# A change to a kernel

A Trainium2 kernel in raw Bass. Each change is traced through the code before it is run; then its result is given, and at the end why.

## The inputs

From the reference program:

~~~python
kernel_name = 'mk_conv_preact_d4_conv_nchw256_e988b3'
~~~

The reference program's inputs, by name, type and shape:

~~~text
x: float32 [4, 256, 64, 64]
L0_conv_conv_w: float32 [256, 256]
L0_conv_bn1_g: float32 [256]
L0_conv_bn1_b: float32 [256]
L0_conv_bn1_m: float32 [256]
L0_conv_bn1_v: float32 [256]
L0_conv_dw_w: float32 [256, 1, 3, 3]
L0_conv_dw_b: float32 [256]
L0_conv_dwbn_g: float32 [256]
L0_conv_dwbn_b: float32 [256]
L0_conv_dwbn_m: float32 [256]
L0_conv_dwbn_v: float32 [256]
L0_conv_off_w: float32 [72, 256]
L0_conv_off_b: float32 [72]
L0_conv_mask_w: float32 [36, 256]
L0_conv_mask_b: float32 [36]
L0_conv_inproj_w: float32 [256, 256]
L0_conv_inproj_b: float32 [256]
L0_conv_outproj_w: float32 [256, 256]
L0_conv_outproj_b: float32 [256]
L0_conv_bn2_g: float32 [256]
L0_conv_bn2_b: float32 [256]
L0_conv_bn2_m: float32 [256]
L0_conv_bn2_v: float32 [256]
L0_conv_se_down_w: float32 [64, 256]
L0_conv_se_down_b: float32 [64]
L0_conv_se_up_w: float32 [256, 64]
L0_conv_se_up_b: float32 [256]
L0_conv_fc1_w: float32 [1024, 256]
L0_conv_fc1_b: float32 [1024]
L0_conv_fc2_w: float32 [256, 1024]
L0_conv_fc2_b: float32 [256]
L1_conv_base_kernel: float32 [8, 32, 32, 3, 3]
L1_conv_ap_w1: float32 [64, 256]
L1_conv_ap_b1: float32 [64]
L1_conv_ap_w2: float32 [8, 64]
L1_conv_ap_b2: float32 [8]
L1_conv_meta_w1: float32 [64, 256]
L1_conv_meta_b1: float32 [64]
L1_conv_meta_w2: float32 [256, 64]
L1_conv_meta_b2: float32 [256]
L2_conv_w_qkv: float32 [1536, 256]
L2_conv_w_out: float32 [256, 512]
L2_conv_b_out: float32 [256]
L2_conv_gamma: float32 [256]
L2_conv_beta: float32 [256]
L3_conv_w_hw: float32 [64, 4, 3, 3]
L3_conv_b_hw: float32 [64]
L3_conv_s_hw: float32 []
L3_conv_w_w: float32 [64, 4, 1, 11]
L3_conv_b_w: float32 [64]
L3_conv_s_w: float32 []
L3_conv_w_h: float32 [64, 4, 11, 1]
L3_conv_b_h: float32 [64]
L3_conv_s_h: float32 []
~~~

## The kernel

This version passes the check below. Parts that the changes do not touch are left out, as marked.

~~~python
from contextlib import ExitStack
import concourse.bass as bass
from concourse import mybir
ALU = mybir.AluOpType
ACT = mybir.ActivationFunctionType
AX_X = mybir.AxisListType.X
F32 = mybir.dt.float32
F16 = mybir.dt.float16
U32 = mybir.dt.uint32
B, C, H, W = 4, 256, 64, 64
P = 128
KC = C // P
HW = H * W
CHUNK = 512
ROWS = CHUNK // W
CHUNKS = HW // CHUNK
PAIRS = CHUNKS // 2
SUBS = CHUNK // P
TILES = HW // P
G, K2 = 4, 9
GC = C // G
PTS = G * K2
CORNERS = 4
DIL = 6
FC = 4 * C // P
HEADS, DH = 8, 64
HID = HEADS * DH
KH = HID // P
CG = 32
# ... lines 30 to 37 left out
HALFP = HW // 2
# ... lines 39 to 48 left out
START = 2
OBUFS = 3
HALF = TILES // 2
# ... lines 52 to 76 left out
R_SIZE = R_ME2 + C
Q_Q, Q_K, Q_V, Q_O = 0, KC * HID, 2 * KC * HID, 3 * KC * HID
Q_SIZE = Q_O + KH * C
WA_SIZE = R_SIZE + KC * K2 * P
WB_SIZE = Q_SIZE + 3 * 1024 + 512
assert A_SIZE <= WA_SIZE and F_SIZE <= WB_SIZE
class Own:
    def __init__(self, eng, sem):
        self.eng, self.sem, self.n, self.at, self.k = eng, sem, 0, 0, 0
    def enter(self, it, per):
        self.at, self.per, self.k = it * per, per, 0
# ... lines 88 to 90 left out
        self.at, self.k = 0, 0
    def link(self, ins):
        self.k += 1
        ins.then_inc(self.sem, 1)
        self.eng.wait_ge(self.sem, self.at + (self.n + self.k))
    def settle(self):
        self.n, self.k = self.n + self.k, 0
def network_kernel(nc, x, par, wa, wr, wf, wq, w3, out):
    ctx = ExitStack()
    with ctx:
# ... lines 101 to 105 left out
        def sem(name):
            if name not in sems:
                sems[name] = ctx.enter_context(nc.semaphore(name))
            return sems[name]
# ... lines 110 to 118 left out
        wa_sb = sb("wa_sb", [P, WA_SIZE])
# ... lines 120 to 125 left out
        img1 = sb("img1", [P, KC * HW])
        img2 = sb("img2", [P, IMG2])
        cb = sb("cb", [P, 4 * 1024])
        stats = sb("stats", [P, KC * CHUNKS * 6])
        ostats = sb("ostats", [P, KC * B * CHUNKS * 6])
        sm = sb("sm", [P, 504])
        PS = ctx.enter_context(nc.psum_tensor("PS", [P, 8, 512], F32))
        wps = PS[:, 7, 0:PTS * CORNERS]
        def v(name, k=None, rows=P):
            a, w = COL[name]
            return params[0:rows, a:a + w] if k is None else params[0:rows, a + k:a + k + 1]
# ... lines 137 to 149 left out
        a_hid, m_hid, ang, sin_c, cos_c, mod = small(1), small(1), small(2), small(2), small(2), small(2)
# ... lines 151 to 164 left out
        def terms(b, half):
            if b == 0:
                n = HALF * PTS
                slots = [img1[:, TILES * 3 * PTS + j * n:TILES * 3 * PTS + (j + 1) * n] for j in range(8)]
                at = TILES * 3 * PTS + 8 * n
# ... lines 170 to 178 left out
        i2 = [img2[:, j * 1024:(j + 1) * 1024] for j in range(9)]
        def seg(t, start, n):
            return t[:, bass.ds(start, n)]
        def chunk_of(t, k, c):
            return seg(t, c * CHUNK + k * HW, CHUNK)
        def padded(k, c, dy, dx):
            return seg(img2, c * (ROWS * YPITCH) + (k * YPLANE + dy * YPITCH + dx), ROWS * YPITCH)\
                .rearrange("p (r x) -> p r x", x=YPITCH)[:, :, 0:W]
# ... lines 187 to 195 left out
        wa_end = wa_sb[:, L3_TAPS * P:].bitcast(F16)
# ... lines 197 to 201 left out
        def pair_rows(s, j, form, part, d, dx):
            pitch, top, left = PAD_FORM[form]
            return seg(pads[j][form][part], s * (PAIR_ROWS * pitch) + ((top + d) * pitch + left + dx), PAIR_ROWS * pitch)\
                .rearrange("p (r x) -> p r x", x=pitch)[:, :, 0:W]
        def interior(form, late=0):
            pitch, top, left = PAD_FORM[form]
            at = (top + late) * pitch + left
            return padf[form][:, at:at + H // 2 * pitch].rearrange("p (r x) -> p r x", x=pitch)[:, :, 0:W]
# ... lines 210 to 213 left out
        def rows(ap):
            return ap.rearrange("p (r x) -> p r x", x=W)
        def wseg(region, a, n):
            return region[:, a:a + n]
        x_img = x.rearrange("b (k p) h w -> b p k (h w)", p=P)
        out_img = out.rearrange("b (k p) h w -> b p k (h w)", p=P)
        def done(eng, name, n):
# ... lines 221 to 226 stand in the diff
        store_sems = [f"{name}{h}" for name in ("y_stored", "t_stored", "o_stored") for h in range(2)] \
            + ["d_stored", "q_stored"]
        block = ctx.enter_context(nc.Block())
        ENG = ("sp", "pe", "act", "dve")
        class Barrier:
            def __init__(self, eng, me):
                self.eng, self.me, self.n = eng, me, 0
            def __call__(self):
                self.n += 1
                if self.me == "sp":
                    self.eng.sem_inc(sem("sp_phase"), 1)
                else:
                    self.eng.drain().then_inc(sem(self.me + "_phase"), 1)
                for e in ENG:
                    if e != self.me:
                        self.eng.wait_ge(sem(e + "_phase"), self.n)
        plan = [("A", 0, None)] + [("A", b, 0) for b in range(1, B)] + [("REST", None, 0)]
        for k in range(1, B):
            plan += [("F", k - 1, k), ("L1", k - 1, k), ("L2", k - 1, k)] + [("REST", None, k)] * (k < B - 1)
# ... lines 246 to 259 stand in the diff
                self.share = len(self.left)
            def give(self, part_of=1, whole=1):
                for _ in range(min(len(self.left), -(-self.share * part_of // whole))):
                    self.unit(*self.left.pop(0))
# ... lines 264 to 266 left out
            def ended(self, part, gi, turns=PAIRS):
                self.apart = True
                if gi is not None:
                    self.taken[gi] = self.taken.get(gi, 0) + TURNS[part] * turns
# ... lines 271 to 277 left out
            def rest(self, eng, gi, after=None):
                first = self.taken.get(gi, 0)
                if first < TILES:
                    with eng.Fori(0, TILES - first) as i:
                        for g in range(G):
                            self.unit(gi, i + first, g, 0)
                        if after:
                            after(gi, i + first, 1)
                self.taken[gi] = TILES
        @block.gpsimd
        def _(pool):
            def unit(b, t, g, stage, at):
                pool.wait_ge(sem("ring_free"), t * G + (b * TILES * G + g + 1))
                pool.sem_inc(sem("unit_begun"), 1)
# ... lines 292 to 297 left out
            def quad(b, i, last):
                for stage in range(2):
                    pool.wait_ge(sem("idx_staged"), i * 2 + (b * TILES // 2 + stage + 1))
                    for h in range(2):
                        t = i * 4 + (2 * stage + h)
                        for g in range(G):
                            if h == 1 and g == G - 1 and not (last and stage == 1):
                                pool.wait_ge(sem("ring_free"), t * G + (b * TILES * G + g + 1))
                                nc.gpsimd.tensor_copy(idx_stage[:, 1 - stage, :], seg(idx[:, b % 2, :], t * PTS + PTS, 2 * PTS))\
                                    .then_inc(sem("idx_staged"), 1)
                            unit(b, t, g, stage, h * PTS)
            for b in range(B):
# ... lines 310 to 316 left out
                first = 0
                if b == 0:
                    first = HALF // 4 - 1
                    with pool.Fori(0, first) as i:
                        quad(b, i, False)
                    pool.wait_ge(sem("idx_loaded"), 16)
                with pool.Fori(0, TILES // 4 - 1 - first) as i:
                    quad(b, i + first, False)
                quad(b, TILES // 4 - 1, True)
        @block.sync
        def _(sp):
            for name in two_deep:
                sp.sem_inc(sem(name), START)
            for name in ("cS", "cQT"):
                sp.sem_inc(sem(name), 1)
            sp.sem_inc(sem("ring_free"), G)
            barrier = Barrier(sp, "sp")
            loads = {"wa": 0, "wb": 0}
            def store_sums(b, first, n):
                for j in range(n):
                    t = first + j
# ... lines 338 to 343 left out
            def load_weights(b, half):
                part = slice(half * HALF * PTS * CORNERS, (half + 1) * HALF * PTS * CORNERS)
                sp.dma_start(wt[:, part], w_dram[b][:, part]).then_inc(sem(f"wt_loaded{half}"), 16)
# ... lines 347 to 349 left out
            def chunks(part, gi, body, last_body=None, sums_first=False):
                def turn(i, run, streaming=True):
                    if not sums_first:
                        run(i)
                    if gi is not None and streaming:
                        store_sums(gi, i * TURNS[part] + stream.taken.get(gi, 0), TURNS[part])
                    if sums_first:
                        run(i)
                turns = PAIRS - 1 if last_body else PAIRS
                with sp.Fori(0, turns) as i:
                    turn(i, body)
                if last_body:
                    turn(turns, last_body, part != "L2b")
                stream.ended(part, gi, turns if part == "L2b" else PAIRS)
            def A(b, gi):
                if b == 0:
                    sp.dma_start(params[:], par).then_inc(sem("par_loaded"), 16)
                for k in range(KC):
                    sp.dma_start(img1[:, k * HW:(k + 1) * HW], x_img[b][:, k, :]).then_inc(sem(f"x_loaded{k}"), 16)
# ... lines 369 to 373 left out
                if b == 0:
                    sp.wait_ge(sem("zeros"), 1)
                    pieces = [(t, first, slot) for t in tab for slot in range(2) for first in (slot * HW, slot * HW + W // 2)]
                    for (t, first, slot), name in zip(pieces, store_sems + ["pads_stored"] * (len(pieces) - len(store_sems))):
# ... lines 378 to 418 left out
                sp.dma_start(idx_dram[b], img1[:, 0:TILES * PTS].bitcast(U32)).then_inc(sem("w_stored"), 16)
# ... lines 420 to 425 left out
            def F(b, gi):
# ... lines 427 to 461 left out
            def L1(b, gi):
# ... lines 463 to 521 left out
            def L3():
# ... lines 523 to 531 left out
                def store(b, q, first, n):
                    for par in range(2):
                        dst = out[b][q * SC:(q + 1) * SC].rearrange("c (r two) x -> two c r x", two=2)[par]
                        src = x3[b % 2][par * SC:(par + 1) * SC, q * HALFP + first * W:q * HALFP + (first + n) * W]
                        sp.dma_start(dst[:, first:first + n, :], rows(src)).then_inc(sem(f"out_stored{q}"), 16)
# ... lines 537 to 576 left out
        def _(pe):
            barrier = Barrier(pe, "pe")
            count = {"wa": 0, "wb": 0, "gn": 0}
            def mm(o, l, r, start, stop, **kw):
                return nc.tensor.matmul(o, l, r, start=start, stop=stop, **kw)
# ... lines 582 to 584 left out
            def group_average():
                count["gn"] += 1
                pe.wait_ge(sem("gn_moments"), count["gn"])
                mm(PS[:, 6, 0:4], v("gavg"), ms, True, True).then_inc(sem("gn_grouped"), 1)
            def loop(body):
                with pe.Fori(0, PAIRS) as i:
                    body(i)
            def A(b):
                loaded("wa")
                conv = wseg(wa_sb, A_CONV, 512)
                inp, om = wseg(wa_sb, A_INP, 512), wseg(wa_sb, A_OM, 6 * PTS)
# ... lines 596 to 599 left out
                for oc in range(KC):
                    for k in range(KC):
                        last = mm(PS[:, 6, oc:oc + 1], conv[:, k * C + oc * P:k * C + (oc + 1) * P], gn_t[:, k:k + 1],
# ... lines 603 to 605 left out
                def a1(i):
                    for h in range(2):
                        n, c = i * 2 + (b * CHUNKS + h), i * 2 + h
                        room(pe, "aZ", n)
                        for oc in range(KC):
                            for k in range(KC):
                                last = mm(PS[:, 2 * h + oc, :], conv[:, k * C + oc * P:k * C + (oc + 1) * P],
                                          chunk_of(img1, k, c), k == 0, k == KC - 1)
                        last.then_inc(sem("aC"), 1)
# ... lines 615 to 624 stand in the diff
                        last.then_inc(sem("aX"), 1)
                loop(a1)
                barrier()
                def depthwise(c, h):
                    for tap in range(K2):
                        last = mm(rows(PS[:, 2 * h, :]), wseg(wa_sb, A_DW + tap * P, P),
                                  padded(0, c, tap // 3, tap % 3), tap == 0, tap == K2 - 1)
                    last.then_inc(sem("dD"), 1)
                def a2(i, last_pair=False):
                    for h in range(2):
                        n, c = i * 2 + (b * CHUNKS + h), i * 2 + h
                        if not last_pair:
                            done(pe, "dZ", n)
                            depthwise(c + 2, h)
                        done(pe, "dT", n)
                        room(pe, "dE", n)
                        for s in range(SUBS):
                            for k in range(KC):
                                last = mm(PS[:, 4 + h, s * 3 * PTS:(s + 1) * 3 * PTS],
# ... lines 644 to 653 left out
            def F(b):
                loaded("wb")
                outp, fc1, fc2 = wseg(wb_sb, F_OUT, 512), wseg(wb_sb, F_FC1, KC * 4 * C), wseg(wb_sb, F_FC2, FC * C)
                def f1(i):
                    for h in range(2):
                        n, m = i * 2 + (b * CHUNKS + h), i + b * PAIRS
                        pe.wait_ge(sem(f"fD{h}"), m * 16 + 16)
                        room(pe, "fC", n)
                        for k in range(KC):
                            for s in range(SUBS):
                                last = nc.tensor.transpose(PS[:, 2 * h + k, s * P:(s + 1) * P],
                                                           i2[h][:, s * C + k * P:s * C + (k + 1) * P], v("ident"))
                        last.then_inc(sem("fT"), 1)
# ... lines 667 to 676 stand in the diff
                barrier()
                pe.wait_ge(sem("se_mean"), b + 1)
                for k in range(KC):
                    last = mm(PS[0:64, 7, 0:1], wseg(wb_sb, F_DOWN, KC * 64)[:, k * 64:(k + 1) * 64], xmean[:, k:k + 1],
# ... lines 681 to 683 left out
                for oc in range(KC):
                    last = mm(PS[:, 6, oc:oc + 1], wb_sb[0:64, F_UP + oc * P:F_UP + (oc + 1) * P], s_hid[0:64, 0:1], True, True)
                last.then_inc(sem("se_products"), 1)
                pe.wait_ge(sem("se_gate"), b + 1)
                for hc in range(FC):
                    for k in range(KC):
                        last = mm(PS[:, 5, hc:hc + 1], fc1[:, k * 4 * C + hc * P:k * 4 * C + (hc + 1) * P], s_gc[:, k:k + 1],
# ... lines 691 to 693 left out
                def f2(i):
                    for h in range(2):
                        n, c = i * 2 + (b * CHUNKS + h), i * 2 + h
                        def up(q):
                            room(pe, "gB", n * 4 + q)
                            for j in range(2):
                                for k in range(KC):
                                    at = k * 4 * C + (2 * q + j) * P
                                    last = mm(PS[:, 2 * (q % 2) + j, :], fc1[:, at:at + P], chunk_of(img1, k, c),
                                              k == 0, k == KC - 1)
                            last.then_inc(sem("gH"), 1)
# ... lines 705 to 716 stand in the diff
                        up(1)
                        down(0)
                        up(2)
                        down(1)
# ... lines 721 to 723 left out
                loop(f2)
                barrier()
            def L1(b):
# ... lines 727 to 729 left out
                for j, at in enumerate((R_AP1, R_ME1)):
                    for k in range(KC):
                        last = mm(PS[0:64, 6, j:j + 1], wa_sb[:, at + k * 64:at + (k + 1) * 64], pooled[:, k:k + 1],
# ... lines 733 to 735 left out
                for j, (at, hid) in enumerate(((R_AP2, a_hid), (R_ME2, m_hid))):
                    for oc in range(KC):
                        last = mm(PS[:, 5, 2 * j + oc:2 * j + oc + 1], wa_sb[0:64, at + oc * P:at + (oc + 1) * P], hid[0:64, :],
# ... lines 739 to 741 left out
                def l1(i):
                    for h in range(2):
                        n, c = i * 2 + (b * CHUNKS + h), i * 2 + h
                        room(pe, "lX", n)
                        for k in range(KC):
                            for tap in range(K2):
                                at = R_SIZE + (k * K2 + tap) * P
# ... lines 749 to 755 stand in the diff
                group_average()
                barrier()
                wq_, wk_ = wseg(wb_sb, Q_Q, KC * HID), wseg(wb_sb, Q_K, KC * HID)
                wv_, wo_ = wseg(wb_sb, Q_V, KC * HID), wseg(wb_sb, Q_O, KH * C)
                kx = wseg(wb_sb, Q_SIZE, 1024)
                kxt, bd, mt = wseg(wb_sb, Q_SIZE + 1024, 1024), wseg(wb_sb, Q_SIZE + 3072, 512), wseg(wb_sb, Q_SIZE + 2048, 1024)
                E_, QS = img2[:, 2048:4096], img2[:, 4096:6144]
                def keys(n, h, first=False):
                    pe.wait_ge(sem("cXN"), n + 1)
                    if not first:
                        pe.wait_ge(sem("cQs"), n * 2)
                    for half in range(2):
                        for m in (2 * half, 2 * half + 1):
                            for k in range(KC):
                                last = mm(PS[:, m, :], wk_[:, k * HID + m * P:k * HID + (m + 1) * P],
                                          i2[h][:, k * CHUNK:(k + 1) * CHUNK], k == 0, k == KC - 1)
                        last.then_inc(sem("cK"), 1)
                def la(i, last_pair=False):
                    for h in range(2):
                        n = i * 2 + (b * CHUNKS + h)
                        xn = i2[h]
# ... lines 777 to 779 left out
                        for s in range(SUBS):
                            for k in range(KC):
                                last = nc.tensor.transpose(PS[:, s // 2, (s % 2) * C + k * P:(s % 2) * C + (k + 1) * P],
                                                           xn[:, k * CHUNK + s * P:k * CHUNK + (s + 1) * P], v("ident"))
                        last.then_inc(sem("cX"), 1)
                        for half in range(2):
# ... lines 786 to 789 left out
                                pe.wait_ge(sem("cXT"), n + 1)
                            for s in (2 * half, 2 * half + 1):
                                for k in range(KC):
                                    last = mm(PS[:, (s + 2) % 4, :], xn[:, k * CHUNK + s * P:k * CHUNK + (s + 1) * P],
# ... lines 794 to 802 stand in the diff
                            done(pe, "cET", n * 4 + s)
                            if s == 0:
                                pe.wait_ge(sem("cS"), n + 1)
                            et = i2[8][:, (s % 2) * 512:(s % 2 + 1) * 512]
                            for m in range(KH):
                                last = mm(PS[:, 4 + m // 2, (m % 2) * C:(m % 2 + 1) * C], et[:, m * P:(m + 1) * P],
                                          cb[:, s * C:(s + 1) * C],
                                          s == 0 and m % 2 == 0, s == SUBS - 1, skip_group_check=True)
# ... lines 811 to 819 left out
                        for half in range(2):
                            if not final:
                                pe.wait_ge(sem("cE"), n * 2 + (3 + half))
                            for m in (2 * half, 2 * half + 1):
                                for s in range(SUBS):
                                    last = nc.tensor.transpose(PS[:, m, s * P:(s + 1) * P],
                                                               QS[:, s * HID + m * P:s * HID + (m + 1) * P], v("ident"))
                            last.then_inc(sem("cQT"), 1)
                keys(b * CHUNKS, 0, first=True)
# ... lines 829 to 833 left out
                for k in range(KC):
                    for m in range(KH):
# ... lines 836 to 862 left out
            def L3():
                flat = PS[:].rearrange("p a n -> p (a n)")
                def average(b):
                    pe.wait_ge(sem("e_moments"), b + 1)
                    mm(PS[:, 7, 0:2 * SETS], v("gavg2"), e_ms, True, True).then_inc(sem("e_grouped"), 1)
# ... lines 868 to 898 left out
        def _(act):
            barrier = Barrier(act, "act")
            count = {"gn": 0}
            def A_(o, i, f, **kw):
                return nc.scalar.activation(o, i, f, **kw)
            def loop(func, body):
                nc.scalar.preload_act_table(func)
                with act.Fori(0, PAIRS) as i:
                    body(i)
# ... lines 908 to 911 left out
            def A(b):
# ... lines 913 to 976 left out
            def F(b):
# ... lines 978 to 1007 left out
            def L1(b):
# ... lines 1009 to 1022 left out
                for k in range(KC):
                    last = A_(img2[:, k * YPLANE:(k + 1) * YPLANE].rearrange("p (r x) -> p r x", x=YPITCH)[:, 1:H + 1, 1:W + 1],
                              rows(img1[:, k * HW:(k + 1) * HW]), ACT.Identity, bias=gn_t[:, k:k + 1], scale=gn_s[:, k:k + 1])
                barrier()
                barrier()
            def L2(b):
                deviation()
                barrier()
                E_, QS, QC = img2[:, 2048:4096], img2[:, 4096:6144], img2[:, 6144:8192]
                def normalised(c, h):
                    for k in range(KC):
                        last = A_(i2[h][:, k * CHUNK:(k + 1) * CHUNK], chunk_of(img1, k, c), ACT.Identity,
                                  bias=gn_t[:, k:k + 1], scale=gn_s[:, k:k + 1])
                    last.then_inc(sem("cXN"), 1)
                def exponentials(n):
                    act.wait_ge(sem("cS"), n + 1)
                    for half in range(2):
                        act.wait_ge(sem("cM"), n * 2 + (1 + half))
                        A_(kalpha[:, 2 * half:2 * half + 2], kdif[:, 2 * half:2 * half + 2], ACT.Exp)
                        for m in (2 * half, 2 * half + 1):
                            last = A_(E_[:, m * CHUNK:(m + 1) * CHUNK], PS[:, m, :], ACT.Exp, bias=kneg[:, m:m + 1],
                                      accum_out=esum[:, m:m + 1])
                        last.then_inc(sem("cE"), 1)
                def la(i, last_pair=False):
                    for h in range(2):
                        n, c = i * 2 + (b * CHUNKS + h), i * 2 + h
                        act.wait_ge(sem("cX"), n + 1)
                        A_(cb[:, 0:SUBS * C], PS[:, 0:2, :].rearrange("p a n -> p (a n)"), ACT.Copy).then_inc(sem("cXT"), 1)
# ... lines 1051 to 1057 stand in the diff
                        if not last_pair:
                            normalised(c + 2, h)
                        if not (last_pair and h == 1):
                            exponentials(n + 1)
                        act.wait_ge(sem("q_stored"), n * 16 + 16)
                        for half in range(2):
                            act.wait_ge(sem("cQT"), n * 2 + (2 + half))
                            A_(QC[:, half * 1024:(half + 1) * 1024], PS[:, 2 * half:2 * half + 2, :].rearrange("p m n -> p (m n)"),
                               ACT.Copy).then_inc(sem("cQC"), 1)
# ... lines 1067 to 1076 left out
                A_(kxt, PS[:, 0:2, :].rearrange("p m n -> p (m n)"), ACT.Copy).then_inc(sem("kxt_ready"), 1)
                act.wait_ge(sem("ctx_products"), b * 3 + 3)
                A_(mt, PS[:, 3:5, :].rearrange("p m n -> p (m n)"), ACT.Copy)
                barrier()
                def lb(i):
                    for h in range(2):
                        n, m_, c = i * 2 + (b * CHUNKS + h), i + b * PAIRS, i * 2 + h
                        done(act, "bP", n)
# ... lines 1085 to 1093 left out
            def L3():
# ... lines 1095 to 1097 left out
                def scaled(b):
                    for q in range(SETS):
                        m = b * SETS + q
                        act.wait_ge(sem(f"e_o{m % OBUFS}"), 16 * (m // OBUFS + 1))
                        at = q % 2 * KC + q // 2
                        A_(obuf[m % OBUFS], obuf[m % OBUFS], ACT.Identity, bias=obn4[:, SETS + at:SETS + at + 1], scale=obn4[:, at:at + 1])\
                            .then_inc(sem("eB"), 1)
                def normalised(b):
# ... lines 1106 to 1108 left out
                    for form in range(3):
# ... lines 1110 to 1119 left out
                        A_(pads[b % 2][form][0], padf[form], ACT.Copy).then_inc(sem("eP"), 1)
# ... lines 1121 to 1137 left out
        def _(dve):
# ... lines 1139 to 1146 left out
            def unit(b, t, g, j):
                if g == 0:
                    if stream.apart:
                        vec.tensor_copy(wps, seg(wt, t * (PTS * CORNERS), PTS * CORNERS)).then_inc(sem("wt_moved"), 1)
                        dve.wait_ge(sem("wt_moved"), t + (b * TILES + 1))
                    else:
                        dve.sem_inc(sem("wt_moved"), 1)
# ... lines 1154 to 1171 left out
            def chunks(part, gi, per, body, last_body=None, sums_first=False):
                if gi is not None:
                    weights_for(gi, part != "F1")
                turns = PAIRS - 1 if last_body else PAIRS
                own.settle()
                with dve.Fori(0, turns) as i:
                    own.enter(i, per)
                    stream.begin(part, gi, i)
                    if sums_first:
                        stream.finish()
                    body(i)
                    stream.finish()
                own.leave(turns)
                if last_body:
                    stream.begin(part, None if part == "L2b" else gi, turns)
                    last_body(turns)
                    stream.finish()
                stream.ended(part, gi, turns if part == "L2b" else PAIRS)
# ... lines 1190 to 1247 left out
            def A(b, gi):
# ... lines 1249 to 1255 left out
                moments_from(stats)
# ... lines 1257 to 1260 left out
                for k in range(KC):
                    w_ = wa_sb[:, A_CONV + k * C:A_CONV + (k + 1) * C]
# ... lines 1263 to 1265 left out
                def a1(i):
                    for h in range(2):
                        n = i * 2 + (b * CHUNKS + h)
                        stream.give(1, 4)
                        done(dve, "aZ", n)
                        leaky(ych[h], ych[h]).then_inc(sem("aY"), 1)
                    for h in range(2):
                        n, m = i * 2 + (b * CHUNKS + h), i + b * PAIRS
# ... lines 1274 to 1280 stand in the diff
                barrier()
                OM = img1[:, 0:TILES * 3 * PTS]
                def depthwise(i, streaming=True):
                    for tap in range(K2):
                        w_ = v("dw_taps", tap)
                        for h in range(2):
                            acc, src = rows(dwacc[h]), padded(1, i * 2 + h, tap // 3, tap % 3)
                            if tap == 0:
# ... lines 1289 to 1291 left out
                        if tap < K2 - 1:
                            link(last)
                        if streaming and tap % 4 == 3:
                            stream.give(1, 16)
                    last.then_inc(sem("dW"), 1)
                def a2(i, last_pair=False):
                    for h in range(2):
                        n = i * 2 + (b * CHUNKS + h)
                        done(dve, "dZ", n)
# ... lines 1301 to 1304 left out
                    for h in range(2):
                        n, c = i * 2 + (b * CHUNKS + h), i * 2 + h
                        done(dve, "dO", n)
                        vec.tensor_tensor(seg(OM, c * (SUBS * 3 * PTS), SUBS * 3 * PTS).rearrange("p (s c) -> p s c", s=SUBS),
# ... lines 1309 to 1312 left out
                def index(half):
# ... lines 1314 to 1320 left out
                    part = slice(t0 * PTS, (t0 + n) * PTS)
# ... lines 1322 to 1350 left out
                    if b == 0:
                        if half == 1:
                            dve.wait_ge(sem("idx_made"), 2)
                            dve.sem_inc(sem("idx_loaded"), 16)
# ... lines 1355 to 1372 left out
                if b == 0:
# ... lines 1374 to 1387 left out
                    for j in range(2):
                        dve.sem_inc(sem(f"wt_loaded{j}"), 16)
                    barrier()
                    return
                chunks("A2", gi, K2 - 1, a2, lambda i: a2(i, True))
# ... lines 1393 to 1395 left out
            def F(b, gi):
                loaded("wb")
                def f1(i):
                    for h in range(2):
                        n, m, c = i * 2 + (b * CHUNKS + h), i + b * PAIRS, i * 2 + h
                        if h == 0:
                            stream.give(1, 2)
# ... lines 1403 to 1409 stand in the diff
                        last.then_inc(sem("fR"), 1)
                        stream.give(1, 4)
                chunks("F1", gi, 0, f1, sums_first=b == B - 1)
                if b == B - 1:
# ... lines 1414 to 1432 left out
                for k in range(KC):
                    w_ = wb_sb[:, F_FC1 + k * 4 * C:F_FC1 + (k + 1) * 4 * C]
# ... lines 1435 to 1437 left out
                def f2(i):
                    for h in range(2):
                        n, m, c = i * 2 + (b * CHUNKS + h), i + b * PAIRS, i * 2 + h
                        for q in range(4):
                            done(dve, "gZ", n * 4 + q)
                            room(dve, "gD", n * 4 + q)
                            for j in range(2):
                                half = slice(j * CHUNK, (j + 1) * CHUNK)
                                last = vec.scalar_tensor_tensor(out=i2[6 + q % 2][:, half], in0=PS[:, 2 * (q % 2) + j, :],
                                                                scalar=fb[:, 2 * q + j:2 * q + j + 1],
                                                                in1=i2[4 + q % 2][:, half], op0=ALU.add, op1=ALU.max)
                            last.then_inc(sem("gB"), 1)
                            stream.give(1, 8)
# ... lines 1451 to 1457 stand in the diff
                        dve.wait_ge(sem(f"gXl{h}"), m * 16 + 16)
                        for oc in range(KC):
                            last = vec.tensor_tensor(chunk_of(img1, oc, c), i2[8][:, oc * CHUNK:(oc + 1) * CHUNK],
                                                     i2[2 + h][:, oc * CHUNK:(oc + 1) * CHUNK], ALU.add)
                        last.then_inc(sem("gX"), 1)
                        done(dve, "gX", n)
                        for k in range(KC):
                            vec.bn_stats(seg(stats, c * 6 + k * 48, 6), chunk_of(img1, k, c))
                chunks("F2", gi, 2, f2)
                barrier()
            def L1(b, gi):
                clear_borders()
                moments_from(stats)
# ... lines 1471 to 1483 left out
                link(vec.tensor_scalar(mod, mz, 1.0, None, ALU.add))
                link(vec.reciprocal(mod, mod))
# ... lines 1486 to 1512 left out
                acc = cb[:, KC * K2 * K2:KC * K2 * (K2 + CG)].rearrange("p (k t o) -> p k t o", k=KC, t=K2)
                prod = cb[:, KC * K2 * (K2 + CG):KC * K2 * (K2 + 2 * CG)].rearrange("p (k t o) -> p k t o", k=KC, t=K2)
                base = wseg(wa_sb, R_BASE, KC * K2 * CG).rearrange("p (k t o) -> p k t o", k=KC, t=K2)
                lt4 = lt.rearrange("p (k t o) -> p k t o", k=KC, t=K2)
                for n in range(K2):
                    dst = acc if n == 0 else prod
                    for k in range(KC):
                        last = vec.tensor_tensor(dst[:, k], base[:, k, n, :].unsqueeze(1).to_broadcast([P, K2, CG]),
                                                 cf[:, n, k * K2:(k + 1) * K2].unsqueeze(2).to_broadcast([P, K2, CG]), ALU.mult)
# ... lines 1522 to 1524 left out
                for q in range(P // CG):
                    r_ = slice(q * CG, (q + 1) * CG)
# ... lines 1527 to 1529 left out
                def l1(i):
                    for h in range(2):
                        n, c = i * 2 + (b * CHUNKS + h), i * 2 + h
                        stream.give(1, 4)
                        done(dve, "lC", n)
                        for k in range(KC):
                            last = vec.scalar_tensor_tensor(out=chunk_of(img1, k, c), in0=PS[:, 2 * h + k, :], scalar=mod[:, k:k + 1],
                                                            in1=chunk_of(img1, k, c), op0=ALU.mult, op1=ALU.add)
                        last.then_inc(sem("lX"), 1)
                        done(dve, "lX", n)
# ... lines 1540 to 1546 stand in the diff
                bd = wseg(wb_sb, Q_SIZE + 3072, 512)
                loaded("wb")
                vec.memset(kmax, -3.0e38)
                vec.memset(ksum, 0.0)
                vec.memset(kx, 0.0)
                vec.memset(bd, 0.0)
                moments_from(stats)
                barrier()
                QS = img2[:, 4096:6144]
                def maximum(n):
                    for half in range(2):
                        s2 = slice(2 * half, 2 * half + 2)
# ... lines 1559 to 1566 left out
                def la(i, last_pair=False):
                    for h in range(2):
# ... lines 1569 to 1582 left out
                        for s in range(SUBS):
                            part = slice(s * HEADS, (s + 1) * HEADS)
# ... lines 1585 to 1628 left out
            def quantise():
                loaded("wa")
                at = 0
# ... lines 1632 to 1639 left out
            def L3():
# ... lines 1641 to 1688 left out
                def finish(b, half, form):
                    for i in range(2):
                        k = b * 12 + half * 6 + form * 2 + i
                        dve.wait_ge(sem("eC"), k + 1)
                        at = (form + 1) * HALFP + (half * 2 + i) * CHUNK
# ... lines 1694 to 1730 left out
def _lay_out(i):
# ... lines 1732 to 1768 left out
    tap = np.arange(K2)
# ... lines 1770 to 1822 left out
~~~

## The check

Each version is built for the chip and then run in the instruction-level simulator with its race detector on. The run must end, and the outputs must be finite and agree with the reference within bounds. A version can fail by a data race, a semaphore race, a deadlock, NaN or inf, wrong values, a read of memory that it has not written, or a refusal by the build. The simulator fills memory that was never written with NaN and refuses most reads of bytes that still belong to an earlier tile.

## Change 1, to the kernel above

~~~diff
--- before.py
+++ after.py
@@ -221,6 +221,8 @@
             eng.wait_ge(sem(name), n + (START + 1))
         def room(eng, name, n):
             eng.wait_ge(sem(name), n + 1)
+        def packed(n):
+            return START + (B - 1) * CHUNKS + n
         two_deep = ["aZ", "aY", "aC", "aP", "aX", "aXE", "dZ", "dT", "dD", "dO", "dE",
                     "fT", "fC", "fO", "fR", "gH", "gZ", "gB", "gD", "gX", "lC", "lX",
                     "cKs", "cET", "cQC", "bP", "bO", "bS"]
@@ -246,14 +248,22 @@
         plan += [("F", B - 1, B - 1), ("L1", B - 1, None), ("L2", B - 1, None), ("L3", None, None)]
         TURNS = {"A1": 1, "A2": 1, "F1": 1, "F2": 2, "L1": 2, "L2a": 2, "L2b": 1,
                  "L1 last": 1}
-        APART = ("A2", "L1", "L1 last", "L2b")
+        APART = ("A1", "A2", "F1", "F2", "L1", "L1 last", "L2a", "L2b")
+        def turned_bank(b, s):
+            return 6 + (s % 2 if b == B - 1 else 0)
+        def deep(phase, b):
+            return b == (0 if phase == "A" else B - 1)
+        def pair(phase, b, h):
+            return 6 if h and deep(phase, b) else 4
+        def emptied(eng, name, phase, b, n):
+            eng.wait_ge(sem(name), n + (1 if deep(phase, b) else START))
         class Stream:
             def __init__(self, unit, turned=None):
                 self.unit, self.turned, self.taken, self.left = unit, turned, {}, []
                 self.apart = True
             def begin(self, part, gi, i):
                 self.left = []
-                self.apart = part in APART
+                self.apart = part in APART and not (part == "F1" and gi == B - 1)
                 if gi is not None:
                     n = TURNS[part]
                     self.left = [(gi, i * n + (self.taken.get(gi, 0) + j), g, j) for j in range(n) for g in range(G)]
@@ -615,10 +625,10 @@
                     for h in range(2):
                         n = i * 2 + (b * CHUNKS + h)
                         done(pe, "aY", n)
-                        room(pe, "aXE", n)
+                        emptied(pe, "aXE", "A", b, n)
                         for s in range(SUBS):
                             for k in range(KC):
-                                last = mm(PS[:, 4 + 2 * h + s // 2, (s % 2) * C:(s % 2 + 1) * C],
+                                last = mm(PS[:, pair("A", b, h) + s // 2, (s % 2) * C:(s % 2 + 1) * C],
                                           ych[h][:, k * CHUNK:(k + 1) * CHUNK].rearrange("p (x s) -> p s x", s=SUBS)[:, s, :],
                                           inp[:, k * C:(k + 1) * C],
                                           k == 0, k == KC - 1)
@@ -667,10 +677,10 @@
                     for h in range(2):
                         n = i * 2 + (b * CHUNKS + h)
                         done(pe, "fC", n)
-                        room(pe, "fR", n)
+                        emptied(pe, "fR", "F", b, n)
                         for oc in range(KC):
                             for k in range(KC):
-                                last = mm(PS[:, 4 + 2 * h + oc, :], outp[:, k * C + oc * P:k * C + (oc + 1) * P],
+                                last = mm(PS[:, pair("F", b, h) + oc, :], outp[:, k * C + oc * P:k * C + (oc + 1) * P],
                                           i2[4 + h][:, k * CHUNK:(k + 1) * CHUNK], k == 0, k == KC - 1)
                         last.then_inc(sem("fO"), 1)
                 loop(f1)
@@ -705,12 +715,12 @@
                         def down(q):
                             done(pe, "gB", n * 4 + q)
                             if q == 0:
-                                room(pe, "gX", n)
+                                emptied(pe, "gX", "F", b, n)
                             hb = i2[6 + q % 2]
                             for j in range(2):
                                 for oc in range(KC):
                                     at = (2 * q + j) * C + oc * P
-                                    last = mm(PS[:, 4 + 2 * h + oc, :], fc2[:, at:at + P], hb[:, j * CHUNK:(j + 1) * CHUNK],
+                                    last = mm(PS[:, pair("F", b, h) + oc, :], fc2[:, at:at + P], hb[:, j * CHUNK:(j + 1) * CHUNK],
                                               q == 0 and j == 0, q == 3 and j == 1)
                             last.then_inc(sem("gD"), 1)
                         up(0)
@@ -749,7 +759,25 @@
                                 last = mm(PS[:, 2 * h + k, :].rearrange("p (r x) -> p r x", x=W), wseg(wa_sb, at, P),
                                           padded(k, c, tap // 3, tap % 3), tap == 0, tap == K2 - 1)
                         last.then_inc(sem("lC"), 1)
-                loop(l1)
+                def l1_packed(quad, k):
+                    if quad:
+                        pe.wait_ge(sem("lX"), packed(k + 1))
+                    for tap in range(K2):
+                        for j in range(4):
+                            for r in range(4):
+                                to = (r + j) % 4
+                                at = R_SIZE + (k * K2 + tap) * P + r * CG
+                                rs, os_ = slice(r * CG, (r + 1) * CG), slice(to * CG, (to + 1) * CG)
+                                last = mm(rows(PS[os_, 2 * j + k, :]), wa_sb[rs, at:at + CG],
+                                          padded(k, quad * 4 + j, tap // 3, tap % 3)[rs], tap == 0, tap == K2 - 1,
+                                          tile_position=(r * CG, to * CG), skip_group_check=True)
+                    last.then_inc(sem("lC"), 1)
+                if b < B - 1:
+                    loop(l1)
+                else:
+                    for quad in range(2):
+                        for k in range(KC):
+                            l1_packed(quad, k)
                 barrier()
             def L2(b):
                 loaded("wb")
@@ -794,9 +822,9 @@
                                               wq_[:, k * HID:(k + 1) * HID], k == 0, k == KC - 1)
                             last.then_inc(sem("cQ"), 1)
                         def turn_(s):
-                            pe.wait_ge(sem("cET"), n * 4 + (s + 1))
+                            pe.wait_ge(sem("cET"), n * 4 + (s + (1 if b == B - 1 else START)))
                             for m in range(KH):
-                                last = nc.tensor.transpose(PS[:, 6 + s % 2, m * P:(m + 1) * P],
+                                last = nc.tensor.transpose(PS[:, turned_bank(b, s), m * P:(m + 1) * P],
                                                            E_[:, m * CHUNK + s * P:m * CHUNK + (s + 1) * P], v("ident"))
                             last.then_inc(sem("cTT"), 1)
                         def product(s):
@@ -1051,7 +1079,7 @@
                         for s in range(SUBS):
                             act.wait_ge(sem("cTT"), n * 4 + (s + 1))
                             room(act, "cKs", n * 4 + s)
-                            A_(i2[8][:, (s % 2) * 512:(s % 2 + 1) * 512], PS[:, 6 + s % 2, :], ACT.Copy).then_inc(sem("cET"), 1)
+                            A_(i2[8][:, (s % 2) * 512:(s % 2 + 1) * 512], PS[:, turned_bank(b, s), :], ACT.Copy).then_inc(sem("cET"), 1)
                             if s < 2:
                                 act.wait_ge(sem("cQs"), n * 2 + (1 + s))
                                 A_(QS[:, s * 1024:(s + 1) * 1024], QS[:, s * 1024:(s + 1) * 1024], ACT.Exp).then_inc(sem("cQe"), 1)
@@ -1274,7 +1302,7 @@
                         done(dve, "aX", n)
                         dve.wait_ge(sem(f"t_stored{h}"), m * (16 * TAB_STORES) + 16)
                         vec.tensor_tensor(xpt[h].rearrange("p (s c) -> p s c", s=SUBS),
-                                          PS[:, 4 + 2 * h:6 + 2 * h, :].rearrange("p a (s c) -> p (a s) c", s=2),
+                                          PS[:, pair("A", b, h):pair("A", b, h) + 2, :].rearrange("p a (s c) -> p (a s) c", s=2),
                                           v("inproj_row").unsqueeze(1).to_broadcast([P, SUBS, C]), ALU.add)\
                             .then_inc(sem("aXE"), 1)
                 chunks("A1", gi, 0, a1)
@@ -1403,7 +1431,7 @@
                         done(dve, "fO", n)
                         dve.wait_ge(sem(f"fY{h}"), m * 16 + 16)
                         for oc in range(KC):
-                            last = vec.scalar_tensor_tensor(out=chunk_of(img1, oc, c), in0=PS[:, 4 + 2 * h + oc, :],
+                            last = vec.scalar_tensor_tensor(out=chunk_of(img1, oc, c), in0=PS[:, pair("F", b, h) + oc, :],
                                                             scalar=v("outproj_b", oc),
                                                             in1=i2[2 + h][:, oc * CHUNK:(oc + 1) * CHUNK],
                                                             op0=ALU.add, op1=ALU.add)
@@ -1451,7 +1479,7 @@
                         done(dve, "gD", n * 4 + 3)
                         dve.wait_ge(sem(f"gYl{h}"), m * 16 + 16)
                         for oc in range(KC):
-                            last = vec.scalar_tensor_tensor(out=i2[8][:, oc * CHUNK:(oc + 1) * CHUNK], in0=PS[:, 4 + 2 * h + oc, :],
+                            last = vec.scalar_tensor_tensor(out=i2[8][:, oc * CHUNK:(oc + 1) * CHUNK], in0=PS[:, pair("F", b, h) + oc, :],
                                                             scalar=v("fc2_b", oc), in1=i2[h][:, oc * CHUNK:(oc + 1) * CHUNK],
                                                             op0=ALU.add, op1=ALU.add)
                         link(last)
@@ -1540,7 +1568,27 @@
                         for k in range(KC):
                             vec.bn_stats(seg(stats, c * 6 + k * 48, 6), chunk_of(img1, k, c))
                         stream.give(1, 4)
-                chunks("L1" if gi != B - 1 else "L1 last", gi, 0, l1)
+                def l1_packed(quad, k):
+                    n = quad * KC + k
+                    dve.wait_ge(sem("lC"), packed(n + 1))
+                    for j in range(4):
+                        img = chunk_of(img1, k, quad * 4 + j)
+                        width = (P, CG, 2 * CG, CG)[j]
+                        for first in range(0, P, width):
+                            to = slice(first, first + width)
+                            at = (first + j * CG) % P
+                            last = vec.scalar_tensor_tensor(out=img[to], in0=PS[at:at + width, 2 * j + k, :],
+                                                            scalar=mod[to, k:k + 1], in1=img[to], op0=ALU.mult, op1=ALU.add)
+                    last.then_inc(sem("lX"), 1)
+                    dve.wait_ge(sem("lX"), packed(n + 1))
+                    for j in range(4):
+                        vec.bn_stats(seg(stats, (quad * 4 + j) * 6 + k * 48, 6), chunk_of(img1, k, quad * 4 + j))
+                if b < B - 1:
+                    chunks("L1" if gi != B - 1 else "L1 last", gi, 0, l1)
+                else:
+                    for quad in range(2):
+                        for k in range(KC):
+                            l1_packed(quad, k)
                 barrier()
             def L2(b, gi):
                 kx = wseg(wb_sb, Q_SIZE, 1024)
~~~

### Trace

1. Hunks in order.
   - (a) New helper `packed(n) = START + (B-1)*CHUNKS + n`, which is 26 + n.
   - (b) `APART` gains A1, F1, F2, L2a. Helpers `turned_bank`, `deep`, `pair`, `emptied` are new, and `begin` excepts F1 with gi = 3. This touches `wps` in bank 7 and `wt_moved`.
   - (c) PE A1: banks `pair("A",b,h)`, wait on `aXE`.
   - (d) PE F1: `fR`, `pair("F",..)`.
   - (e) PE F2: `gX`, `pair("F",..)`.
   - (f) PE L1, b = 3: tiled 32x32 matmuls over all eight banks, `lC`/`lX`.
   - (g), (h) PE and ACT in L2a: `turned_bank`, `cET`.
   - (i), (j), (k) DVE reads of `pair(...)` in A1, F1, F2.
   - (l) DVE L1, b = 3: packed evacuation, `img1`, `stats`, `lC`/`lX`.

2. Bank 7 and `apart`. When `stream.apart` holds, a unit with g = 0 runs `vec.tensor_copy(wps, ...)` with `wps = PS[:, 7, 0:PTS * CORNERS]`. Does PE write bank 7 in a loop that streams? From `plan`: A has gi None for b = 0 and gi 0 for b = 1..3. `pair("A",b,1)` is 6 only at b = 0, where `left` is empty. For b = 1..3 both h use banks 4, 5. F runs as (0,1), (1,2), (2,3), (3,3). For b = 0..2, pair is 4, so bank 7 is free. At (3,3) F1 writes banks 6, 7 for h = 1, and `begin` sets `apart` False because gi == 3, so `unit` takes the `sem_inc` branch. Closed for A1 and F1.

3. F2 at b = 3: deep banks 6, 7 with `apart` True. Would units run? `chunks("F2", gi, 2, f2)` would stream only if gi were still 3. The lines after `if b == B - 1:` are left out. F1 at (3,3) feeds f1 with sums of image 3 in that same phase. Counting for gi = 3: 4 (F1) + 8 (F2) + 1 (`stream.extra` in L1) + 4 (L1 last) + 8 (L2a) + 3 (L2b) + 4 (F1) = 32 of `TILES` = 32, so 8 more turns in F2 would run past the image. Two readings fit, gi cleared or units absent; nothing printed shows a unit in F2 at b = 3. No finding rests on it.

4. L2a: b = 0..2 have gi 1..3 and `turned_bank` gives 6 for every s; b = 3 has gi None and banks 6, 7. `keys` and the query products use banks 0..3, `product` uses banks 4, 5. Bank 7 is left to `wps`. ACT reads the same `turned_bank(b, s)`, so writer and reader agree.

5. Mixed `wt_moved` increments: each tile raises it once in either branch, and the wait `t + (b*TILES+1)` sits on the same engine after its own copy. The count is unchanged by the wider `APART`. The rest of `unit` is left out, but the pattern is that of A2 and L1, which were apart, L1 with two tiles per turn.

6. `emptied` arithmetic. The semaphores begin at 2. With b = 0 in A, the wait is n + 1, so n − 1 releases: two deep, on alternate bank pairs. Otherwise n + 2, so n releases: one deep on banks 4, 5. At b = 1, n = 8 needs 10, met by 8 releases of image 0. At n = 9 it needs 11, the release of n = 8. Is that a cycle? DVE in a1 does both `aY` increments first, then for h = 0 waits `aX` and releases `aXE`. PE issued h = 0 before waiting. No cycle. The last, n = 31, needs 33: 31 releases, given by n = 30.

7. F1: PE finishes both transposes, then h = 0 gives `fO`; DVE h = 0 waits `fO` and `fY0` and gives `fR`; then PE h = 1. DVE's release does not wait for h = 1. For b = 3, n = 24 waits 25, two deep on separate pairs. Closed by `last.then_inc(sem("fR"), 1)`.

8. F2: `down(0)` of n waits for n `gX` releases when not deep. `gX(n-1)` follows DVE's read of banks 4, 5 into `i2[8]`, then `link`, then the add. It needs `gD` of (n−1, q = 3), which PE issued earlier, and the load `gXl`. The PE instructions between are `up(0)`, `up(1)`, in banks 0..3, gated by `gB`, which DVE raises before `gX(n-1)`. No cycle, and the accumulated pair is not overwritten before it is read.

9. `turn_`, b < 3: the wait is 4n + s + 2, so 4n + s copies are done. Turn 1 needs copy 0. ACT's copy 0 needs `cTT` and `room(cKs, 4n)`, 4n − 1 products; those were issued before. Turn 2 needs copy 1, which on ACT follows `wait_ge(sem("cQs"), n*2 + 1)`. Is `cQ` issued before? The half loop that raises `cQ` stands above `def turn_`, so both query products precede every turn. Turn 3 needs copy 2, after `cQs` ≥ 2n + 2, likewise. Copy s needs products only through s − 2, so a turn issued ahead of one product still passes. The exact call order and DVE's part of la are left out. Turn 0 of n + 1 needs copy 4n + 3, which product 3 of n already waited for. For b = 3 the wait equals the old one.

10. L1 packed on PE. Trip quad 0, k = 0, tap 0: j = 0 writes bank 0, r to quadrant r; j = 1 bank 2, r to r + 1; j = 2 bank 4; j = 3 bank 6. Tiles (r, (r+j)%4) cover all 16 once. Do different row tiles meet in one bank × quadrant? The Trainium skill's PSUM page measures the error there, for two row tiles writing one bank × quadrant. Quadrant q of bank 2j + k is always written by r = (q − j) mod 4, over all nine taps, so no. That page also quotes the vendor that different row tiles may not share a bank at once, which is stricter than its measurement; the TensorE page ran 16 tiles with outputs to row-count banks × column-count slices, where each bank holds several column slices. The layout here is of that form. Start bits clear per bank × quadrant, so the four groups in a bank do not clear each other.

11. Operands: lhsT `wa_sb[rs, at:at+CG]` with at + r*CG is the diagonal block of the grouped filter, and rhs is `padded(...)[rs]`, both starting at 32r. Output starts at 32·to. `tile_position=(r*CG, to*CG)` matches both. Output is 512 fp32, one bank. The off-diagonal blocks, zero for 32-channel groups, are omitted.

12. Counts: `lC` holds 26 after 24 chunks. DVE waits `packed(n+1)` = 27, 28, 29, 30; PE raises once per call. PE quad 1 waits `lX` ≥ 27 for k = 0, ≥ 28 for k = 1, which DVE raises after n = 0 and n = 1. Even and odd banks stay apart meanwhile. Does any other engine wait on the four missing counts? ACT's L1 ends with two barriers and no such wait printed; the sync part is left out.

13. First writes to banks 4..7: bank 6 held squeeze products and bank 5 the gates. `mod` and the filters in `wa_sb` derive from these, and ACT's image write precedes a `barrier()` that matches one before the loop. `Barrier` drains, so those reads are over. The closing `barrier()` protects bank 6 for `group_average`.

14. DVE packed reads. j = 0: width 128 at 0. j = 1: first 0, 32, 64, 96 read 32, 64, 96, 0. j = 2: 0 reads 64, 64 reads 0, width 64. j = 3: reads 96, 0, 32, 64. Each inverts `to = (r + j) % 4`. Is the shifted PSUM input legal? The Trainium skill's VectorE page has the back end compare SBUF start partitions only; `img[to]`, `mod[to]` start alike, and only one tensor is in PSUM. The `bn_stats` reads follow the `lX` wait, and slots (quad*4+j)*6 + 48k cover all 16.

15. Skipping `chunks` at b = 3: `own.k` stays unsettled, yet `link` uses n + k and the next `settle` adds it; with per = 0 nothing is lost.

16. Weighing: no fault follows from the printed lines. The riskiest new access is the 16-tile write over eight banks, closed by the fixed row tile per bank × quadrant and `pe.wait_ge(sem("lX"), packed(k + 1))`. The residue is hidden waits on `lX` and the hidden F2 case. The forecast is a pass.

Verdict before the run: it passes the check (chance of passing: 83 in 100).

### Result

The version passed the check. It also gave the right result on a Trainium2 chip.

## Why change 1 passed

A near version failed with a data race:

~~~text
PsumBankConflict: PSUM bank conflict (core 0): Activation READ(PS) and the earlier PE WRITE(PS) both use PSUM bank 6, partitions 0-31, and nothing orders them: the earlier instruction is PE instruction #1502 and engine Activation is only synchronized with PE instructions through #1500.
Prior Instruction I-8526 :  PE Matmult out=[dt.float32@PS_set+3456:[[4096, 128], [1, 128]]] in=[dt.float32@params_set+424:[[1204, 128], [1, 128]], dt.float32@img2_set+3584:[[9216, 128], [1, 128]]] start_tensor_calc=True stop_tensor_calc=True is_transpose=True tile_size=(128, 128) tile_position=(0, 0)  update:S[cTT]++1
[cut]
~~~

From that version to this one (the hunks that bear on the fault; 2 others are left out):

~~~diff
--- before.py
+++ after.py
@@ -224,10 +224,4 @@
         def packed(n):
             return START + (B - 1) * CHUNKS + n
-        def turned_half(b, s, half):
-            return PS[:, 6 + (s % 2 if b == B - 1 else 0), half * 256:(half + 1) * 256]
-        def half_turned(n, s, half):
-            return n * 8 + s * 2 + half + 1
-        def half_copied(n, s, half):
-            return n * 8 + s * 2 + half + 5
         two_deep = ["aZ", "aY", "aC", "aP", "aX", "aXE", "dZ", "dT", "dD", "dO", "dE",
                     "fT", "fC", "fO", "fR", "gH", "gZ", "gB", "gD", "gX", "lC", "lX",
@@ -828,16 +823,11 @@
                             last.then_inc(sem("cQ"), 1)
                         def turn_(s):
-                            for half in range(2):
-                                if b == B - 1:
-                                    pe.wait_ge(sem("cET"), half_copied(n, s - 2, half))
-                                else:
-                                    pe.wait_ge(sem("cET"), half_copied(n, s - 1, half))
-                                for j in range(2):
-                                    m = 2 * half + j
-                                    last = nc.tensor.transpose(turned_half(b, s, half)[:, j * P:(j + 1) * P],
-                                                               E_[:, m * CHUNK + s * P:m * CHUNK + (s + 1) * P], v("ident"))
-                                last.then_inc(sem("cTT"), 1)
+                            pe.wait_ge(sem("cET"), n * 4 + (s + (1 if b == B - 1 else START)))
+                            for m in range(KH):
+                                last = nc.tensor.transpose(PS[:, turned_bank(b, s), m * P:(m + 1) * P],
+                                                           E_[:, m * CHUNK + s * P:m * CHUNK + (s + 1) * P], v("ident"))
+                            last.then_inc(sem("cTT"), 1)
                         def product(s):
-                            pe.wait_ge(sem("cET"), half_copied(n, s, 1))
+                            done(pe, "cET", n * 4 + s)
                             if s == 0:
                                 pe.wait_ge(sem("cS"), n + 1)
@@ -1088,9 +1078,7 @@
                         A_(cb[:, 0:SUBS * C], PS[:, 0:2, :].rearrange("p a n -> p (a n)"), ACT.Copy).then_inc(sem("cXT"), 1)
                         for s in range(SUBS):
+                            act.wait_ge(sem("cTT"), n * 4 + (s + 1))
                             room(act, "cKs", n * 4 + s)
-                            for half in range(2):
-                                act.wait_ge(sem("cTT"), half_turned(n, s, half))
-                                at = (s % 2) * 512 + half * 256
-                                A_(i2[8][:, at:at + 256], turned_half(b, s, half), ACT.Copy).then_inc(sem("cET"), 1)
+                            A_(i2[8][:, (s % 2) * 512:(s % 2 + 1) * 512], PS[:, turned_bank(b, s), :], ACT.Copy).then_inc(sem("cET"), 1)
                             if s < 2:
                                 act.wait_ge(sem("cQs"), n * 2 + (1 + s))
~~~

The tightest spot is bank 6 in L2a. For b = 0..2 `turned_bank` gives 6 for every s, so PE's transposes and ACT's copy share one bank. Here all four transposes come before the single `last.then_inc(sem("cTT"), 1)`. ACT copies the whole bank only after `act.wait_ge(sem("cTT"), n * 4 + (s + 1))`. PE's next turn waits for `n * 4 + s + START`; with two starting counts that means 4n + s copies, so every earlier copy is done. At b = 3, s alternates banks 6 and 7.

The near version raised `cTT` after each half, while `turned_half` kept both halves of an s in one bank. ACT could copy half 0 while PE wrote half 1. The message fits: offset 3456 is 6*512 + 384, the last quarter of bank 6. The `img2` offset 3584 is 2048 + 3*512, so m = 3, s = 0, half 1. PE #1502 is that write, and ACT was synchronized only through #1500, likely the end of half 0. The message names no ACT instruction, so its reading half 0 is likely.

The rule is in the message and in the Trainium skill's PSUM page: disjoint columns of one bank and quadrant still collide between engines, so order must be kept by bank and quadrant.

The trace in hindsight. The forecast was right. Steps 4 and 9 decide the L2a banks: writer and reader name the same bank, and each one-deep turn follows the previous copy. Neither quotes ACT's `cTT` wait against the four transposes, the point the near run exposes.

Step 3 is false in "8 more turns in F2": F2 has `PAIRS` = 4 turns of two tiles, so 8 tiles. Its sum of 32 stands.

Steps 3, 9 and 12 left doubts on hidden lines (F2's gi at b = 3, the call order in la, other `lC`/`lX` waits). The pass settles these for the simulator; the chip run shows only a right result there. Step 10's "The layout here is of that form" is not supported: the TensorE page gives as many banks as row tiles, which reads as one bank per row tile, while here all four row tiles write every bank, each in its own quadrant. What the step rests on is that each bank and quadrant is written by one row tile only, while the PSUM page's measured row-tile error is for one bank and quadrant. The stricter vendor wording on row tiles sharing a bank drew no error from the checker, and the chip run gave a right result.

To carry over. When a PSUM handoff between TensorE and ScalarE is split or made shallower, check for each increment that the producer has no later write to the same bank and quadrant that is left unordered with the reader's access, even in other columns.
